# A change to a kernel

A Trainium2 kernel in raw Bass. Each change is traced through the code before it is run; then its result is given, and at the end why.

## The inputs

From the reference program:

~~~python
kernel_name = 'mk_decoder_postln_d2_seqx_r4_793a3d'
~~~

The reference program's inputs, by name, type and shape:

~~~text
x: float32 [16, 100, 256]
ctx_1024: float32 [16, 361, 256]
mask_BxS2_bf1: bool [16, 361]
L0_attn_Wq: float32 [256, 1024]
L0_attn_bq: float32 [1024]
L0_attn_Wk: float32 [256, 256]
L0_attn_bk: float32 [256]
L0_attn_Wv: float32 [256, 1024]
L0_attn_bv: float32 [1024]
L0_attn_sink_scalars: float32 [64, 1, 1]
L0_attn_v_nulls: float32 [64, 16]
L0_attn_Wo: float32 [256, 256]
L0_attn_bo: float32 [256]
L0_xattn_Wq: float32 [256, 256]
L0_xattn_bq: float32 [256]
L0_xattn_Wk: float32 [256, 256]
L0_xattn_bk: float32 [256]
L0_xattn_Wv: float32 [256, 256]
L0_xattn_bv: float32 [256]
L0_xattn_Wo: float32 [256, 256]
L0_xattn_bo: float32 [256]
L0_ffn_base_W: float32 [256, 256]
L0_ffn_base_b: float32 [256]
L0_ffn_disc_mu: float32 [8, 256]
L0_ffn_disc_sigma: float32 [8, 256]
L0_ffn_down_W: float32 [8, 256, 64]
L0_ffn_down_b: float32 [8, 64]
L0_ffn_up_W: float32 [8, 64, 256]
L0_ffn_up_b: float32 [8, 256]
L0_ffn_conv_W: float32 [8, 256, 256]
L0_ffn_conv_b: float32 [8, 256]
L1_attn_Wq: float32 [256, 256]
L1_attn_bq: float32 [256]
L1_attn_Wv: float32 [256, 256]
L1_attn_bv: float32 [256]
L1_attn_hyperplanes: float32 [17, 6]
L1_xattn_g_x: float32 [256]
L1_xattn_b_x: float32 [256]
L1_xattn_g_l: float32 [256]
L1_xattn_b_l: float32 [256]
L1_xattn_Wq: float32 [256, 1024]
L1_xattn_Wkv: float32 [256, 2048]
L1_xattn_Wout: float32 [1024, 256]
L1_xattn_g_o: float32 [256]
L1_xattn_b_o: float32 [256]
L1_ffn_Wr: float32 [256, 8]
L1_ffn_br: float32 [8]
L1_ffn_W1: float32 [8, 256, 1024]
L1_ffn_W2: float32 [8, 1024, 256]
~~~

## The kernel

This version passes the check below. Parts that the changes do not touch are left out, as marked.

~~~python
from contextlib import ExitStack
import concourse.bass as bass
import numpy as np
from concourse import mybir
F32 = mybir.dt.float32
U32 = mybir.dt.uint32
U8 = mybir.dt.uint8
BF16 = mybir.dt.bfloat16
ALU = mybir.AluOpType
ACT = mybir.ActivationFunctionType
AX = mybir.AxisListType.X
P = 128
NB, T, D = 16, 100, 256
KD = D // P
# ... lines 15 to 18 left out
SC = 361
EPS = 1e-5
# ... lines 21 to 23 left out
        self.eng, self.sem, self.per = eng, sem, per
    def start(self, i):
        self.base, self.n = i * self.per, 0
    def after(self, ins):
        ins.then_inc(self.sem, 1)
        self.n += 1
        self.eng.wait_ge(self.sem, self.base + self.n)
# ... lines 31 to 43 left out
    def sb(self, name, shape, dt=F32):
        return self.ctx.enter_context(self.nc.sbuf_tensor(f"{self.name}_{name}", shape, dt))
    def ps(self, name, shape):
        return self.ctx.enter_context(self.nc.psum_tensor(f"{self.name}_{name}", shape, F32))
    def sem(self, name):
        self.sems.append(self.nc.alloc_semaphore(f"{self.name}_{name}"))
        return self.sems[-1]
# ... lines 51 to 53 left out
    def want(self, name, shape, src, dt=F32):
        t = self.st.ctx.enter_context(self.st.nc.sbuf_tensor(f"{self.name}_{name}", shape, dt))
        self.pairs.append((t, src))
        return t
# ... lines 58 to 62 left out
    def wait(self, eng):
        eng.wait_ge(self.s_in, 16 * len(self.pairs))
# ... lines 65 to 79 left out
        first, last = isinstance(i, int) and i == 0, isinstance(i, int) and i == NB - 1
# ... lines 81 to 91 left out
        base = NB * len(self.fronts) + (NB - 1) * len(self.backs)
# ... lines 93 to 101 left out
        last = max(self.all.index(s) for s in self.fronts)
# ... lines 103 to 106 left out
def above(eng, sem, n):
    if not isinstance(n, int) or n > 0:
        eng.wait_ge(sem, n)
def over_batches(eng, body, apart=1):
# ... lines 111 to 116 left out
def parts(o):
    return [not isinstance(o, int) or 0 <= o + n < NB for n in (3, 2, 1, 0)]
# ... lines 119 to 126 left out
def self_attention(nc, X, ident, d, later):
# ... lines 128 to 130 left out
    with st:
        sb, ps, sem = st.sb, st.ps, st.sem
# ... lines 133 to 141 left out
        xs = sb("xs", [T, D])
        xT = sb("xT", [P, KD, T])
# ... lines 144 to 160 left out
        stats, mv, rs = sb("stats", [T, 6]), sb("mv", [T, 2]), sb("rs", [T, 2])
        eps = sb("eps", [T, 1])
        gap = sb("gap", [T, 1])
        pS = ps("pS", [P, 4, 512])
        pq = ps("pq", [P, 2, 512])
# ... lines 166 to 168 left out
        s_xs, s_xTp, s_xT = sem("xs_staged"), sem("xT_in_psum"), sem("xT_ready")
# ... lines 170 to 179 left out
        s_cTp, s_cT, s_y, s_yr = sem("ctxT_in_psum"), sem("ctxT_ready"), sem("y_in_psum"), sem("y_read")
        s_mv, s_rs, s_x = sem("ln_stats"), sem("ln_rstd"), sem("x_done")
        s_xb = sem("x_plus_bias")
# ... lines 183 to 186 left out
        with nc.Block() as block:
# ... lines 188 to 202 left out
                def x_turned(f):
                    pe.wait_ge(s_xs, f + 1)
                    above(pe, s_kT, f)
                    for k in range(KD):
                        last = nc.tensor.transpose(pk[:, k * T:(k + 1) * T], xs[:, k * P:(k + 1) * P],
                                                   ident[0:T, 0:T])
                    last.then_inc(s_xTp, 1)
# ... lines 210 to 345 left out
            def _(dv):
# ... lines 347 to 353 left out
                def k_roped(f):
# ... lines 355 to 362 left out
                    A = [ka[:, n].rearrange("p (h c) -> p h c", h=NH) for n in range(4)]
# ... lines 364 to 443 left out
                def normed(o):
                    dv.wait_ge(s_rs, o + 1)
                    nc.vector.tensor_scalar(X[0:T, o, :], y[:], mv[:, 0:1], rs[:, 1:2], ALU.subtract, ALU.mult)\
                        .then_inc(s_x, 1)
# ... lines 448 to 543 left out
                def rstd(o):
                    ac.wait_ge(s_mv, o + 1)
                    above(ac, s_x, o)
                    nc.scalar.activation(rs[:, 0:1], mv[:, 1:2], ACT.Ln, bias=eps[:, 0:1]).then_inc(s_a3, 1)
                    ac.wait_ge(s_a3, o + 1)
                    nc.scalar.activation(rs[:, 1:2], rs[:, 0:1], ACT.Exp, scale=-0.5).then_inc(s_rs, 1)
# ... lines 550 to 600 left out
            def _(po):
# ... lines 602 to 604 left out
                def q_roped(f):
# ... lines 606 to 611 left out
                    A = qa[:, :].rearrange("p (h c) -> p h c", c=DH // 2)
# ... lines 613 to 627 left out
                def body(o, par):
                    F, S, V, O = parts(o)
                    if O:
                        residual(o)
                    if F:
                        staged(o + 3)
                        q_roped(o + 3)
# ... lines 635 to 644 left out
def cross_attention(nc, X, ident, d, w, later):
# ... lines 646 to 654 left out
    NP = 4
    st = Stage(nc, "ca")
    with st:
        sb, ps, sem = st.sb, st.ps, st.sem
# ... lines 659 to 661 left out
        xs, xT = sb("xs", [T, D]), sb("xT", [P, KD, T])
# ... lines 663 to 674 left out
        stats, mv, rs, eps = sb("stats", [T, 6]), sb("mv", [T, 2]), sb("rs", [T, 2]), sb("eps", [T, 1])
        gap = sb("gap", [T, 1])
# ... lines 677 to 682 left out
        s_xs, s_qm = sem("xs_staged"), sem("q_masked")
        s_F, s_R = sem("side_filled"), sem("side_read")
# ... lines 685 to 687 left out
        s_xb, s_y, s_mv, s_ln, s_rs, s_x = (sem(n) for n in ("x_plus_bias", "y_ready", "ln_stats", "ln_log",
                                                             "ln_rstd", "x_done"))
        s_dv = sem("dve_chain")
        side = Side(SLOTS, s_F, s_R)
        with nc.Block() as block:
# ... lines 693 to 818 left out
            def _(dv):
                ch = Chain(dv, s_dv, 0)
                SET = 5
                def step(name, n, i, b):
# ... lines 823 to 830 left out
                    elif name in ("fv0", "fv1"):
                        dv.wait_ge(s_F, n + 1)
                        for c in ((0, 1) if name == "fv0" else (2,)):
                            ins = nc.vector.tensor_tensor(
# ... lines 835 to 838 left out
                    elif name == "bo":
# ... lines 840 to 843 left out
                        for q in range(2):
                            ins = nc.vector.tensor_tensor(
# ... lines 846 to 859 left out
                def normed(i):
                    dv.wait_ge(s_rs, i + 1)
                    nc.vector.tensor_scalar(X[0:T, i, :], y[:], mv[:, 0:1], rs[:, 1:2], ALU.subtract, ALU.mult)\
                        .then_inc(s_x, 1)
# ... lines 864 to 908 left out
            def _(ac):
                def step(name, n, i, b):
                    if name in ("fx", "bp"):
                        ac.wait_ge(s_F, n + 1)
                        dst = xT if name == "fx" else oT
                        nc.scalar.copy(dst[:, :, :].rearrange("p k t -> p (k t)"), pf[:, 0:KD * T]).then_inc(s_R, 1)
                    elif name in ("fc0", "fc1"):
                        ac.wait_ge(s_F, n + 1)
                        nc.scalar.copy(cT[:, int(name[-1]), :], pf[:, 0:SC]).then_inc(s_R, 1)
                    elif name in ("fk0", "fk1"):
                        e = int(name[-1])
                        ac.wait_ge(s_F, n + 1)
                        nc.scalar.activation(kT[b][:, e, :], pf[:, 0:SC], ACT.Identity, bias=bk[:, e:e + 1])\
                            .then_inc(s_R, 1)
                def rstd(i):
                    ac.wait_ge(s_mv, i + 1)
                    nc.scalar.activation(rs[:, 0:1], mv[:, 1:2], ACT.Ln, bias=eps[:, 0:1]).then_inc(s_ln, 1)
                    ac.wait_ge(s_ln, i + 1)
                    nc.scalar.activation(rs[:, 1:2], rs[:, 0:1], ACT.Exp, scale=-0.5).then_inc(s_rs, 1)
                def exps(i, m):
# ... lines 929 to 931 left out
                    for e in range(2):
                        ins = nc.scalar.activation(pr[m % NP][:, e, 0:SC], pS[0:T, 2 * (m % 2) + e, 0:SC], ACT.Exp,
                                                   bias=nm[m % 2][:, e:e + 1])
                    ins.then_inc(s_P, 1)
                def evac(n, quad, m):
                    ac.wait_ge(s_PTp, n + 1)
                    above(ac, s_AV, quad - 1)
                    nc.scalar.copy(pT[m % 4][:], pPT[:, :, 0:NC * T]).then_inc(s_PT, 1)
                def sums(i):
                    ac.wait_ge(s_AV, i * MQ + MQ)
                    nc.scalar.copy(avT[:, :, :].rearrange("p q t -> p (q t)"), pav[:, 0:4 * T]).then_inc(s_av, 1)
# ... lines 943 to 959 left out
                w.wait(ac)
# ... lines 961 to 971 left out
            def _(po):
                def stage(i):
                    if not isinstance(i, int) or i:
                        po.wait_ge(s_R, side.read_of(i - 1, "fx"))
                    nc.gpsimd.tensor_copy(xs[:], X[0:T, i, :]).then_inc(s_xs, 1)
                def residual(i, b):
                    nc.gpsimd.tensor_tensor(xb[b][:], X[0:T, i, :], bo[:], ALU.add).then_inc(s_xb, 1)
                def q_masked(i, b):
# ... lines 980 to 982 left out
                    for e in range(KD):
                        ins = nc.gpsimd.tensor_tensor(
                            qTm[b][:, e, :, :], qb[:, e, :].unsqueeze(1).broadcast_to([P, 2, T]),
                            odd[:, :].unsqueeze(2).broadcast_to([P, 2, T]), ALU.mult)
                    ins.then_inc(s_qm, 1)
# ... lines 988 to 993 left out
                w.wait(po)
                po.wait_ge(s_od, 1)
                q_masked(0, 0)
                ahead(1, 1)
                residual(0, 0)
                ahead(2, 0)
                residual(1, 1)
                ahead(3, 1)
                residual(2, 0)
                with po.Fori(0, (NB - 4) // 2) as j:
                    ahead(2 * j + 4, 0)
                    residual(2 * j + 3, 1)
                    ahead(2 * j + 5, 1)
                    residual(2 * j + 4, 0)
                po.wait_ge(s_x, NB - 2)
                residual(NB - 1, 1)
def adapter_operands(st, d):
# ... lines 1011 to 1017 stand in the diff
    w.wd = w.want("wd", [P, E, KD, R], d["L0_ffn_down_W"].rearrange("e (k p) n -> p e k n", p=P))
    w.wu = w.want("wu", [P, E, D], d["L0_ffn_up_W"].rearrange("e r n -> r e n"))
    w.bd = w.want("bd", [T, E, R], bcast(flat("L0_ffn_down_b"), T))
    w.bu = w.want("bu", [T, E, D], bcast(flat("L0_ffn_up_b"), T))
    w.bc = w.want("bc", [T, E, D], bcast(flat("L0_ffn_conv_b"), T))
# ... lines 1023 to 1029 stand in the diff
        wbT, wcT, wd, wu = w.wbT, w.wcT, w.wd, w.wu
        bd, bu, bc, bb = w.bd, w.bu, w.bc, w.bb
        sel, mu, sg = w.sel, w.mu, w.sg
# ... lines 1033 to 1060 stand in the diff
                sp.wait_ge(s_ix, 1)
                with nc.allow_non_contiguous_dma("16 indices to one row"):
                    sp.dma_start(ixr[:], ix[:, 0:1]).then_inc(s_ixr, 16)
                sp.wait_ge(s_ixr, 16)
            @block.tensor
# ... lines 1066 to 1087 stand in the diff
                n = 0
                for j, lhs in ((0, 1), (1, 0), (2, None)):
                    for k in range(KD):
                        a = ones[:, :] if lhs is None else momT[:, lhs * KD + k, :]
                        last = nc.tensor.matmul(pl[0:NB, 256:256 + E], a, tabT[:, j * KD + k, :],
# ... lines 1093 to 1248 stand in the diff
    w.wqT, w.wvT = (w.want(f"{n}T", [P, KD, D], rows(d[f"t_L1_attn_{n}"])) for n in ("Wq", "Wv"))
    w.bq, w.bv = w.want("bq", [P, KD], cols(d["L1_attn_bq"])), w.want("bv", [T, D], bcast(d["L1_attn_bv"], T))
    w.hmask = w.want("hmask", [P, HG], d["c_hmask"])
    w.hyp = w.want("hyp", [P, HG * NHP], d["t_hyperplanes"])
    w.hb = w.want("hb", [T, NHP], d["L1_attn_hyperplanes"][DH:DH + 1, :].broadcast_to([T, NHP]))
    w.pw = w.want("pw", [T, NH * NHP], d["c_pow2"])
    return w
def bucket_attention(nc, X, ident, d, w):
    NQ, HQ, NHP = 4, 4, 6
    NBK = 2 ** NHP
    SCALE = D ** -0.5
    SLOTS = [["fx"], ["fq"], ["fh"], ["fv", "bo"]]
    st = Stage(nc, "ba")
    with st:
        sb, ps, sem = st.sb, st.ps, st.sem
        wqT, wvT, bq, bv = w.wqT, w.wvT, w.bq, w.bv
        hmask, hyp, hb, pw = w.hmask, w.hyp, w.hb, w.pw
        xs, xT = sb("xs", [T, D]), sb("xT", [P, KD, T])
# ... lines 1267 to 1271 left out
        ones = sb("ones", [T, P], BF16)
        same = sb("same", [T, HQ, T])
        A = [sb(f"A{b}", [T, HQ, T]) for b in range(NQ)]
# ... lines 1275 to 1279 left out
        stats, mv, rs, eps = sb("stats", [T, 6]), sb("mv", [T, 2]), sb("rs", [T, 2]), sb("eps", [T, 1])
        gap = sb("gap", [T, 1])
# ... lines 1282 to 1286 left out
        s_xs, s_F, s_R = sem("xs_staged"), sem("side_filled"), sem("side_read")
# ... lines 1288 to 1290 left out
        s_mv, s_ln, s_rs, s_x = (sem(n) for n in ("ln_stats", "ln_log", "ln_rstd", "x_done"))
        s_dv, s_dq, s_df, s_pl = sem("setup_chain"), sem("quad_chain"), sem("step_chain"), sem("pool_chain")
        side = Side(SLOTS, s_F, s_R)
        with nc.Block() as block:
            @block.tensor
            def _(pe):
                def step(name, n, i, b):
                    if name == "fx":
                        pe.wait_ge(s_xs, i + 1)
# ... lines 1300 to 1323 left out
                    last.then_inc(s_F, 1)
# ... lines 1325 to 1381 left out
            def _(dv):
                SET = 5
                def step(name, n, i, b):
                    if name == "fq":
                        dv.wait_ge(s_F, n + 1)
                        for e in range(KD):
                            ins = nc.vector.tensor_scalar(qT[b][:, e, :], pf[:, e * T:(e + 1) * T], bq[:, e:e + 1],
# ... lines 1389 to 1420 left out
                def normed(i):
                    dv.wait_ge(s_rs, i + 1)
                    nc.vector.tensor_scalar(X[0:T, i, :], y[:], mv[:, 0:1], rs[:, 1:2], ALU.subtract, ALU.mult)\
                        .then_inc(s_x, 1)
# ... lines 1425 to 1470 left out
            def _(ac):
# ... lines 1472 to 1475 left out
                def rstd(i):
                    ac.wait_ge(s_mv, i + 1)
                    nc.scalar.activation(rs[:, 0:1], mv[:, 1:2], ACT.Ln, bias=eps[:, 0:1]).then_inc(s_ln, 1)
                    ac.wait_ge(s_ln, i + 1)
                    nc.scalar.activation(rs[:, 1:2], rs[:, 0:1], ACT.Exp, scale=-0.5).then_inc(s_rs, 1)
                def exps(i, m):
# ... lines 1482 to 1484 left out
                    for e in range(HQ):
                        ins = nc.scalar.activation(pr[m][:, e, :], A[m][:, e, :], ACT.Exp, bias=mx[m][:, e:e + 1])
# ... lines 1487 to 1491 left out
                def sums(i):
                    ac.wait_ge(s_AV, i * NQ + NQ)
                    nc.scalar.copy(avT[:, :, :].rearrange("p q t -> p (q t)"), pav[:, 0:NQ * T]).then_inc(s_av, 1)
# ... lines 1495 to 1559 left out
def latent_attention(nc, X, ident, d, w):
    DX = 64
    NE = NH * DX // P
    NC, SK = 4, SC + T
# ... lines 1564 to 1572 left out
        sb, ps, sem = st.sb, st.ps, st.sem
# ... lines 1574 to 1577 left out
        xs, cn = sb("xs", [T, D]), sb("cn", [P, 3, D])
# ... lines 1579 to 1587 left out
        xb, y0, y1, y2, y3 = (sb(n, [T, D]) for n in ("xb", "y0", "y1", "y2", "y3"))
        cst, cmv, crs = sb("cst", [P, 4, 6]), sb("cmv", [P, 4, 2]), sb("crs", [P, 2, 4])
        stats, mv, rs, eps = sb("stats", [T, 6]), sb("mv", [T, 2]), sb("rs", [T, 2]), sb("eps", [P, 1])
        gap = sb("gap", [T, 1])
# ... lines 1592 to 1596 left out
        s_xs, s_F, s_R = sem("xs_staged"), sem("side_filled"), sem("side_read")
# ... lines 1598 to 1601 left out
        s_xb, s_mv, s_ln, s_rs, s_x = (sem(n) for n in ("x_plus_bias", "ln_stats", "ln_log", "ln_rstd", "x_done"))
# ... lines 1603 to 1873 left out
                def rstd(i, r):
                    ac.wait_ge(s_mv, 2 * i + (r + 1))
                    nc.scalar.activation(rs[:, 0:1], mv[:, 1:2], ACT.Ln, bias=eps[0:T, 0:1]).then_inc(s_ln, 1)
                    ac.wait_ge(s_ln, 2 * i + (r + 1))
                    nc.scalar.activation(rs[:, 1:2], rs[:, 0:1], ACT.Exp, scale=-0.5).then_inc(s_rs, 1)
# ... lines 1879 to 1891 left out
                def sums(n, b, m):
                    ac.wait_ge(s_AV, n + 1)
                    nc.scalar.copy(oT[b][:, m, :], pav[:, m % 4, :]).then_inc(s_av, 1)
# ... lines 1895 to 1962 left out
    E = 8
# ... lines 1964 to 1968 left out
def routed_ffn(nc, X, ident, d, out, rows_in, rows_out, s_zero, w):
    E, F = 8, 1024
    KF = F // P
    st = Stage(nc, "rf")
    with st:
        sb, ps, sem = st.sb, st.ps, st.sem
# ... lines 1975 to 1982 left out
        with rt:
            wr, br, tri, ie, thr, blk = w.wr, w.br, w.tri, w.ie, w.thr, w.blk
            ones = rt.sb("ones", [T, T])
            xs, xT = rt.sb("xs", [T, D]), rt.sb("xT", [P, KD, T])
# ... lines 1987 to 1993 left out
            pt = rt.ps("pt", [P, 512])
            pl, pp = rt.ps("pl", [P, 512]), rt.ps("pp", [P, 512])
            s_xs, s_xTp, s_xT = rt.sem("xs_staged"), rt.sem("xT_in_psum"), rt.sem("xT_ready")
            s_l, s_lg, s_ex = rt.sem("logits_in_psum"), rt.sem("logits_ready"), rt.sem("exp_ready")
            s_oh, s_pp, s_ch = rt.sem("onehot_ready"), rt.sem("prefixes_in_psum"), rt.sem("dve_chain")
            with nc.Block() as block:
                @block.sync
                def _(sp):
                    for e in range(E):
                        sp.dma_start(w1[:, e], rows(d["L1_ffn_W1"][e])).then_inc(s_we[e], 16)
                        sp.dma_start(w2[:, e], rows(d["L1_ffn_W2"][e])).then_inc(s_we[e], 16)
# ... lines 2005 to 2024 left out
                def _(ac):
                    ac.wait_ge(s_lg, 1)
                    nc.scalar.activation(ex[:], lg[:], ACT.Exp, scale=-1.0).then_inc(s_ex, 1)
                    ac.wait_ge(s_ex, 1)
                @block.vector
                def _(dv):
# ... lines 2031 to 2061 left out
                    for s in (1, 2, 4, 8):
# ... lines 2063 to 2065 left out
                        src, n = dst, n + 1
# ... lines 2067 to 2069 left out
                    for s in (1, 2, 4):
                        dst = be[n % 2]
# ... lines 2072 to 2089 left out
                def _(po):
                    po.wait_ge(s_rt, 1)
                    po.wait_ge(s_zero, 16 * NBK)
                    for b in range(NB):
                        po.indirect_dma_start(rows_in[:, :], bass.IndirectOffsetOnAxis(ap=slot[:, b:b + 1], axis=0),
                                              X[0:T, b, :], None).then_inc(s_sc, 16)
                    po.wait_ge(s_sc, 16 * NB)
        bk = Stage(nc, "rb")
        with bk:
            xr = [bk.sb(f"xr{l}", [P, D]) for l in range(2)]
            xT = [bk.sb(f"xT{l}", [P, KD, P]) for l in range(2)]
# ... lines 2101 to 2105 left out
            s_st = [bk.sem(f"block_stored{l}") for l in range(2)]
            s_xTp, s_xT, s_h, s_g = (bk.sem(n) for n in ("xT_in_psum", "xT_ready", "h_in_psum", "gelu_ready"))
            s_gp, s_gT, s_y, s_yr = (bk.sem(n) for n in ("gT_in_psum", "gT_ready", "y_in_psum", "y_ready"))
            with nc.Block() as block:
# ... lines 2110 to 2123 left out
                def _(po):
                    def body(k, l, n):
                        above(po, s_xTp, k - 1)
                        po.dma_start(xr[l][:], rows_in[bass.ds(k * P, P), :]).then_inc(s_xr[l], 16)
                    for k in range(2):
                        body(k, k, 0)
                    with po.Fori(1, NBK // 2) as j:
                        body(2 * j, 0, j)
                        body(2 * j + 1, 1, j)
                @block.tensor
                def _(pe):
# ... lines 2135 to 2140 left out
                    def up(k, l, e):
# ... lines 2142 to 2156 left out
                    def down(k, e):
                        pe.wait_ge(s_gT, k + 1)
                        above(pe, s_yr, k)
                        for f in range(KF):
                            last = nc.tensor.matmul(py[:, 0:D], gT[:, f, :], w2[:, e, f, :],
                                                    start=f == 0, stop=f == KF - 1)
                        last.then_inc(s_y, 1)
                    def expert(k):
                        return pe.value_load(ebu[0:1, bass.ds(k, 1)], min_val=0, max_val=E - 1)
# ... lines 2166 to 2184 left out
                def _(ac):
                    def body(k):
                        ac.wait_ge(s_h, k + 1)
                        above(ac, s_gp, k)
                        nc.scalar.activation(g[:], ph[:, :, :].rearrange("p n c -> p (n c)"), ACT.Gelu).then_inc(s_g, 1)
                    body(0)
                    with ac.Fori(1, NBK) as k:
                        body(k)
# ... lines 2193 to 2223 left out
        with fn:
            y = fn.sb("y", [T, NB, D])
            st6, mv, rs, eps = fn.sb("st6", [T, NB, 6]), fn.sb("mv", [T, NB, 2]), fn.sb("rs", [T, 2, NB]), fn.sb("eps", [T, 1])
            s_ga, s_z, s_sm, s_mv = fn.sem("rows_gathered"), fn.sem("sums_ready"), fn.sem("stats_ready"), fn.sem("means_ready")
            s_ln, s_rs, s_x, s_out = fn.sem("log_ready"), fn.sem("rstd_ready"), fn.sem("x_done"), fn.sem("out_stored")
            s_gb = [fn.sem(f"gathered{b}") for b in range(4)]
            with nc.Block() as block:
                @block.gpsimd
                def _(po):
                    for b in range(NB):
                        po.indirect_dma_start(y[:, b, :], None, rows_out[:, :],
                                              bass.IndirectOffsetOnAxis(ap=slot[:, b:b + 1], axis=0))\
                            .then_inc(s_gb[b // 4], 16)
                @block.vector
                def _(dv):
                    nc.vector.memset(eps[:], EPS).then_inc(s_z, 1)
                    for b in range(NB):
                        if b % 4 == 0:
                            dv.wait_ge(s_gb[b // 4], 64)
                        nc.vector.scalar_tensor_tensor(out=X[0:T, b, :], in0=y[:, b, :], scalar=gate[:, b:b + 1],
                                                       in1=X[0:T, b, :], op0=ALU.mult, op1=ALU.add).then_inc(s_sm, 1)
                        if b:
                            dv.wait_ge(s_sm, b)
                            nc.vector.bn_stats(st6[:, b - 1, :], X[0:T, b - 1, :]).then_inc(s_mv, 1)
                    dv.wait_ge(s_sm, NB)
                    nc.vector.bn_stats(st6[:, NB - 1, :], X[0:T, NB - 1, :]).then_inc(s_mv, 1)
                    dv.wait_ge(s_mv, NB)
                    for b in range(NB):
                        nc.vector.bn_aggr(mv[:, b, :], st6[:, b, :]).then_inc(s_mv, 1)
                    dv.wait_ge(s_rs, 1)
                    for b in range(NB):
                        nc.vector.tensor_scalar(X[0:T, b, :], X[0:T, b, :], mv[:, b, 0:1], rs[:, 1, b:b + 1],
                                                ALU.subtract, ALU.mult).then_inc(s_x, 1)
                @block.scalar
                def _(ac):
                    ac.wait_ge(s_z, 1)
                    ac.wait_ge(s_mv, 2 * NB)
                    nc.scalar.activation(rs[:, 0, :], mv[:, :, 1], ACT.Ln, bias=eps[:, 0:1]).then_inc(s_ln, 1)
                    ac.wait_ge(s_ln, 1)
                    nc.scalar.activation(rs[:, 1, :], rs[:, 0, :], ACT.Exp, scale=-0.5).then_inc(s_rs, 1)
                @block.sync
                def _(sp):
                    o = out.rearrange("b t d -> t b d")
                    for b in range(0, NB, 4):
                        sp.wait_ge(s_x, b + 4)
                        sp.dma_start(o[:, b:b + 4, :], X[0:T, b:b + 4, :]).then_inc(s_out, 16)
                    sp.wait_ge(s_out, 16 * (NB // 4))
def build(nc, d, out):
# ... lines 2272 to 2274 left out
    with st:
        X = st.sb("X", [P, NB, D])
        ident, zero = st.sb("ident", [P, P]), st.sb("zero", [P, D])
        s_in = st.sem("x_loaded")
        s_z, s_zero = st.sem("zero_ready"), st.sem("rows_zeroed")
        with nc.Block() as block:
            @block.vector
            def _(dv):
                nc.vector.memset(zero[:], 0.0).then_inc(s_z, 1)
            @block.sync
            def _(sp):
                sp.dma_start(ident[:], d["c_ident"]).then_inc(s_in, 16)
                sp.dma_start(X[0:T, :, :], d["x"].rearrange("b t d -> t b d")).then_inc(s_in, 16)
                sp.wait_ge(s_z, 1)
                for k in range(NBK):
                    sp.dma_start(rows_in[k * P:(k + 1) * P, :], zero[:]).then_inc(s_zero, 16)
                sp.wait_ge(s_in, 32)
        route_in = router_operands(st, d)
        near = Stage(nc, "near")
        with near:
# ... lines 2295 to 2297 left out
            with far:
                latent_in = latent_operands(far, d)
                with mid:
                    adapter_in, bucket_in = adapter_operands(mid, d), bucket_operands(mid, d)
                    cross_attention(nc, X, ident, d, cross_in, (adapter_in, bucket_in, latent_in))
                    expert_adapter(nc, X, ident, d, adapter_in)
                    bucket_attention(nc, X, ident, d, bucket_in)
                latent_attention(nc, X, ident, d, latent_in)
        routed_ffn(nc, X, ident, d, out, rows_in, rows_out, s_zero, route_in)
def shape_constants():
    f = np.float32
    inv = (f(1.0) / (f(10000.0) ** (np.arange(0, DH, 2, dtype=f) / f(DH)))).astype(f)
    fr = (np.arange(T, dtype=f)[:, None] * inv[None, :]).astype(f)
    s, t = np.arange(T)[:, None], np.arange(T)[None, :]
    return {
        "c_cos": np.cos(fr).astype(f), "c_sin": np.sin(fr).astype(f),
# ... lines 2314 to 2320 stand in the diff
        "c_blocks": np.broadcast_to(np.arange(NBK, dtype=f)[None, :, None], (1, NBK, 8)).copy(),
        "c_ident": np.eye(P, dtype=f),
    }
def turned_weights(w):
    t = {f"t_{n}": np.swapaxes(np.asarray(w[n]), -1, -2)
         for n in ("L0_xattn_Wq", "L0_xattn_Wk", "L0_xattn_Wv", "L0_xattn_Wo", "L0_ffn_conv_W", "L0_ffn_base_W",
                   "L1_attn_Wq", "L1_attn_Wv")}
    h = np.asarray(w["L1_attn_hyperplanes"])
    t["t_hyperplanes"] = np.zeros((P, HG * h.shape[1]), h.dtype)
    for g in range(HG):
        t["t_hyperplanes"][g * DH:(g + 1) * DH, g * h.shape[1]:(g + 1) * h.shape[1]] = h[0:DH]
    return t
def kernel(**inputs):
    import concourse.bacc as bacc
    from concourse.bass_utils import run_bass_kernel_spmd
    nc = bacc.Bacc("TRN2", target_bir_lowering=False, num_devices=1)
# ... lines 2337 to 2347 left out
~~~

## The check

Each version is built for the chip and then run in the instruction-level simulator with its race detector on. The run must end, and the outputs must be finite and agree with the reference within bounds. A version can fail by a data race, a semaphore race, a deadlock, NaN or inf, wrong values, a read of memory that it has not written, or a refusal by the build. The simulator fills memory that was never written with NaN and refuses most reads of bytes that still belong to an earlier tile.

## Change 1, to the kernel above

~~~diff
--- before.py
+++ after.py
@@ -1011,7 +1011,7 @@
     E, R = 8, 64
     flat = lambda n: d[n].rearrange("e r -> (e r)")
     w = Operands(st, "ea")
-    w.sel = w.want("sel", [T, NB, NB], d["c_sel"])
+    w.sel = w.want("sel", [T, 4, 32], d["c_sel"])
     w.mu, w.sg = w.want("mu", [E, D], d["L0_ffn_disc_mu"]), w.want("sg", [E, D], d["L0_ffn_disc_sigma"])
     w.wcT = w.want("wcT", [P, E, KD, D], d["t_L0_ffn_conv_W"].rearrange("e (k p) n -> p e k n", p=P))
     w.wbT = w.want("wbT", [P, KD, D], rows(d["t_L0_ffn_base_W"]))
@@ -1023,7 +1023,8 @@
     w.bb = w.want("bb", [T, D], bcast(d["L0_ffn_base_b"], T))
     return w
 def expert_adapter(nc, X, ident, d, w):
-    E, R = 8, 64
+    E, R, NL = 8, 64, 4
+    NQ = NB // NL
     st = Stage(nc, "ea")
     with st:
         sb, ps, sem = st.sb, st.ps, st.sem
@@ -1033,28 +1034,22 @@
         xsq = sb("xsq", [T, NB, D])
         tab = sb("tab", [E, 3, D])
         tabT = sb("tabT", [P, 3 * KD, E])
-        mom, momT = sb("mom", [NB, 2 * D]), sb("momT", [P, 2 * KD, NB])
+        mom, momT = sb("mom", [P, 2 * D]), sb("momT", [P, 2 * KD, NB])
         ones = sb("ones", [P, NB])
         nl, top = sb("nl", [NB, E]), sb("top", [NB, E])
         ix, ixr = sb("ix", [NB, E], U32), sb("ixr", [1, NB], U32)
-        xs = [sb(f"xs{l}", [T, D]) for l in range(2)]
-        xT = [sb(f"xT{l}", [P, KD, T]) for l in range(2)]
-        hn = [sb(f"hn{l}", [T, P]) for l in range(2)]
-        hT = [sb(f"hT{l}", [P, T]) for l in range(2)]
-        an = [sb(f"an{l}", [T, D]) for l in range(2)]
-        aT = [sb(f"aT{l}", [P, KD, T]) for l in range(2)]
-        y0 = [sb(f"y0{l}", [T, D]) for l in range(2)]
-        y = [sb(f"y{l}", [T, D]) for l in range(2)]
-        stats = [sb(f"stats{l}", [T, 6]) for l in range(2)]
-        mv = [sb(f"mv{l}", [T, 2]) for l in range(2)]
-        rs = [sb(f"rs{l}", [T, 2]) for l in range(2)]
+        xT, aT = ([sb(f"{n}{l}", [P, KD, T]) for l in range(NL)] for n in ("xT", "aT"))
+        hn, hT = [sb(f"hn{l}", [T, P]) for l in range(NL)], [sb(f"hT{l}", [P, T]) for l in range(NL)]
+        an, xc, y = ([sb(f"{n}{l}", [T, D]) for l in range(NL)] for n in ("an", "xc", "y"))
+        stats, mv, rs = ([sb(f"{n}{l}", [T, m]) for l in range(NL)] for n, m in (("stats", 6), ("mv", 2), ("rs", 2)))
         eps = sb("eps", [T, 1])
-        gap = sb("gap", [T, 1])
-        pt = [ps(f"pt{l}", [P, 512]) for l in range(2)]
-        pm, pl = ps("pm", [P, 512]), ps("pl", [P, 512])
+        gap = sb("gap", [T, NL])
+        pt, pc = [ps(f"pt{l}", [P, 512]) for l in range(NL)], [ps(f"pc{l}", [P, 512]) for l in range(NL)]
+        pm, pl, pq = pc[0], pc[1], pc[2]
         s_sq, s_tab, s_tabT, s_tabTr = sem("squares_ready"), sem("tables_ready"), sem("tablesT_in_psum"), sem("tablesT_read")
         s_m, s_mr, s_mT, s_mTr = sem("moments_in_psum"), sem("moments_read"), sem("momentsT_in_psum"), sem("momentsT_read")
         s_l, s_ix, s_ixr, s_dv = sem("losses_in_psum"), sem("indices_ready"), sem("indices_in_a_row"), sem("setup_chain")
+        s_bc = sem("biases_summed")
         with nc.Block() as block:
             @block.sync
             def _(sp):
@@ -1066,22 +1061,23 @@
             def _(pe):
                 w.wait(pe)
                 for part, src in ((0, X), (1, xsq)):
-                    if part:
-                        pe.wait_ge(s_sq, 1)
-                    for b in range(NB):
-                        last = nc.tensor.matmul(pm[0:NB, part * D:(part + 1) * D], sel[:, b, :], src[0:T, b, :],
-                                                start=b == 0, stop=b == NB - 1)
+                    for q in range(NQ):
+                        if part and q % 2 == 0:
+                            pe.wait_ge(s_sq, q // 2 + 1)
+                        for j in range(4):
+                            last = nc.tensor.matmul(pm[32 * j:32 * j + 32, part * D:(part + 1) * D], sel[:, q, :],
+                                                    src[0:T, 4 * q + j, :], start=q == 0, stop=q == NQ - 1)
+                    if not part:
+                        pe.wait_ge(s_tab, 1)
+                        for j in range(3):
+                            for k in range(KD):
+                                turned = nc.tensor.transpose(pl[:, (j * KD + k) * E:(j * KD + k + 1) * E],
+                                                             tab[:, j, k * P:(k + 1) * P], ident[0:E, 0:E])
+                        turned.then_inc(s_tabT, 1)
                 last.then_inc(s_m, 1)
-                pe.wait_ge(s_tab, 1)
-                for j in range(3):
-                    for k in range(KD):
-                        last = nc.tensor.transpose(pl[:, (j * KD + k) * E:(j * KD + k + 1) * E],
-                                                   tab[:, j, k * P:(k + 1) * P], ident[0:E, 0:E])
-                last.then_inc(s_tabT, 1)
                 pe.wait_ge(s_mr, 1)
                 for k in range(2 * KD):
-                    last = nc.tensor.transpose(pm[:, k * NB:(k + 1) * NB], mom[:, k * P:(k + 1) * P],
-                                               ident[0:NB, 0:NB])
+                    last = nc.tensor.transpose(pq[:, k * P:(k + 1) * P], mom[:, k * P:(k + 1) * P], ident[:, :])
                 last.then_inc(s_mT, 1)
                 pe.wait_ge(s_mTr, 1)
                 pe.wait_ge(s_tabTr, 1)
@@ -1093,156 +1089,196 @@
                                                 start=n == 0, stop=n == 3 * KD - 1)
                         n += 1
                 last.then_inc(s_l, 1)
+            @block.gpsimd
+            def _(po):
+                w.wait(po)
+                for l in range(NL):
+                    nc.gpsimd.memset(hn[l][:, R:P], 0.0)
+                nc.gpsimd.tensor_tensor(bc[:], bc[:], bb[:, :].unsqueeze(1).broadcast_to([T, E, D]), ALU.add)\
+                    .then_inc(s_bc, 1)
+                po.wait_ge(s_bc, 1)
             @block.vector
             def _(dv):
                 ch = Chain(dv, s_dv, 0)
                 ch.base, ch.n = 0, 0
-                nc.vector.tensor_tensor(xsq[:], X[0:T, :, :], X[0:T, :, :], ALU.mult).then_inc(s_sq, 1)
-                nc.vector.memset(eps[:], EPS)
-                nc.vector.memset(ones[:], 1.0)
-                for l in range(2):
-                    nc.vector.memset(hn[l][:, R:P], 0.0)
                 w.wait(dv)
                 ch.after(nc.vector.tensor_tensor(sg[:], sg[:], sg[:], ALU.mult))
                 ch.after(nc.vector.reciprocal(tab[:, 0, :], sg[:]))
                 ch.after(nc.vector.tensor_tensor(sg[:], mu[:], tab[:, 0, :], ALU.mult))
                 ch.after(nc.vector.tensor_scalar(tab[:, 1, :], sg[:], -2.0, None, ALU.mult))
+                nc.vector.memset(eps[:], EPS)
+                nc.vector.memset(ones[:], 1.0)
                 nc.vector.tensor_tensor(tab[:, 2, :], mu[:], sg[:], ALU.mult).then_inc(s_tab, 1)
-                dv.wait_ge(s_m, 1)
-                nc.vector.tensor_scalar(mom[:], pm[0:NB, :], 1.0 / T, None, ALU.mult).then_inc(s_mr, 1)
+                h = NB // 2
+                for q in range(2):
+                    nc.vector.tensor_tensor(xsq[:, q * h:(q + 1) * h, :], X[0:T, q * h:(q + 1) * h, :],
+                                            X[0:T, q * h:(q + 1) * h, :], ALU.mult).then_inc(s_sq, 1)
                 dv.wait_ge(s_tabT, 1)
                 nc.vector.tensor_copy(tabT[:, :, :].rearrange("p j e -> p (j e)"), pl[:, 0:3 * KD * E])\
                     .then_inc(s_tabTr, 1)
+                dv.wait_ge(s_m, 1)
+                nc.vector.tensor_scalar(mom[:], pm[:, :], 1.0 / T, None, ALU.mult).then_inc(s_mr, 1)
                 dv.wait_ge(s_mT, 1)
-                nc.vector.tensor_copy(momT[:, :, :].rearrange("p j e -> p (j e)"), pm[:, 0:2 * KD * NB])\
-                    .then_inc(s_mTr, 1)
-                ch.after(nc.vector.tensor_tensor(bc[:], bc[:], bb[:, :].unsqueeze(1).broadcast_to([T, E, D]), ALU.add))
+                for k in range(2 * KD):
+                    ins = nc.vector.tensor_copy(
+                        momT[:, k, :].rearrange("p (q j) -> p q j", j=4),
+                        pq[:, k * P:(k + 1) * P].rearrange("p (j q) -> p q j", j=4)[:, 0:NQ, :])
+                ins.then_inc(s_mTr, 1)
                 dv.wait_ge(s_l, 1)
                 ch.after(nc.vector.tensor_scalar(nl[:], pl[0:NB, 256:256 + E], -1.0, None, ALU.mult))
                 ch.after(nc.vector.max(top[:], nl[:]))
                 nc.vector.max_index(ix[:], top[:], nl[:]).then_inc(s_ix, 1)
                 dv.wait_ge(s_ix, 1)
-        pc = [ps(f"pc{l}", [P, 512]) for l in range(2)]
-        def over_pairs(eng, body):
-            body(-1)
-            with eng.Fori(0, NB // 2 - 1) as t:
-                body(t)
-            body(NB // 2 - 1)
-        def parts(t):
-            return [not isinstance(t, int) or t < NB // 2 - 1, not isinstance(t, int) or t >= 0]
-        s_xs = [sem(f"xs_staged{l}") for l in range(2)]
-        s_F = [sem(f"step_filled{l}") for l in range(2)]
-        s_R = [sem(f"step_read{l}") for l in range(2)]
-        s_ch = [sem(f"ln_chain{l}") for l in range(2)]
-        s_mv, s_ln, s_rs, s_x = ([sem(f"{n}{l}") for l in range(2)] for n in ("ln_stats", "ln_log", "ln_rstd", "x_done"))
-        NS = 6
+        s_xp, s_xT, s_dp, s_hn = sem("xT_in_psum"), sem("xT_ready"), sem("down_in_psum"), sem("down_ready")
+        s_hp, s_hT, s_up, s_an = sem("hT_in_psum"), sem("hT_ready"), sem("up_in_psum"), sem("up_ready")
+        s_ap, s_aT, s_yp, s_y = sem("aT_in_psum"), sem("aT_ready"), sem("conv_in_psum"), sem("y_ready")
+        s_xc, s_st, s_mv, s_ln, s_rs, s_x = (sem(n) for n in ("x_plus_bias", "ln_sums", "ln_stats", "ln_log",
+                                                               "ln_rstd", "x_done"))
+        def expert(eng, n):
+            return eng.value_load(ixr[0:1, n:n + 1], min_val=0, max_val=E - 1)
         with nc.Block() as block:
             @block.gpsimd
             def _(po):
-                def body(t):
-                    if parts(t)[0]:
-                        for l in range(2):
-                            above(po, s_F[l], NS * t + 1)
-                            nc.gpsimd.tensor_copy(xs[l][:], X[0:T, 2 * t + (l + 2), :]).then_inc(s_xs[l], 1)
-                over_pairs(po, body)
+                for n in range(NB):
+                    above(po, s_y, n - NL + 1)
+                    nc.gpsimd.tensor_tensor(xc[n % NL][:], X[0:T, n, :], bc[:, expert(po, n), :], ALU.add)\
+                        .then_inc(s_xc, 1)
             @block.tensor
             def _(pe):
-                def body(t):
-                    if not parts(t)[0]:
-                        return
-                    e = [pe.value_load(ixr[0:1, bass.ds(2 * t + (l + 2), 1)], min_val=0, max_val=E - 1)
-                         for l in range(2)]
-                    for s in range(NS):
-                        for l in range(2):
-                            if s == 0:
-                                pe.wait_ge(s_xs[l], t + 2)
-                            above(pe, s_R[l], NS * t + (NS + s))
-                            if s == 0:
-                                for k in range(KD):
-                                    last = nc.tensor.transpose(pt[l][:, k * T:(k + 1) * T], xs[l][:, k * P:(k + 1) * P],
-                                                               ident[0:T, 0:T])
-                            elif s == 1:
-                                for k in range(KD):
-                                    last = nc.tensor.matmul(pt[l][0:T, 256:256 + R], xT[l][:, k, :], wd[:, e[l], k, :],
-                                                            start=k == 0, stop=k == KD - 1)
-                            elif s == 2:
-                                last = nc.tensor.transpose(pt[l][:, 384:384 + T], hn[l][:, :], ident[0:T, 0:T])
-                            elif s == 3:
-                                last = nc.tensor.matmul(pt[l][0:T, 0:D], hT[l][0:R, :], wu[0:R, e[l], :],
-                                                        start=True, stop=True)
-                            elif s == 4:
-                                for k in range(KD):
-                                    last = nc.tensor.transpose(pt[l][:, 256 + k * T:256 + (k + 1) * T],
-                                                               an[l][:, k * P:(k + 1) * P], ident[0:T, 0:T])
-                            else:
-                                for k in range(KD):
-                                    last = nc.tensor.matmul(pc[l][0:T, 0:D], aT[l][:, k, :], wcT[:, e[l], k, :],
-                                                            start=False, stop=k == KD - 1)
-                            last.then_inc(s_F[l], 1)
-                        if s in (1, 3):
-                            for k in range(KD):
-                                nc.tensor.matmul(pc[s // 2][0:T, 0:D], xT[s // 2][:, k, :], wbT[:, k, :],
-                                                 start=k == 0, stop=False)
-                over_pairs(pe, body)
+                def x_turned(n):
+                    for k in range(KD):
+                        last = nc.tensor.transpose(pt[n % NL][:, k * T:(k + 1) * T], X[0:T, n, k * P:(k + 1) * P],
+                                                   ident[0:T, 0:T])
+                    last.then_inc(s_xp, 1)
+                def down(n, e):
+                    pe.wait_ge(s_xT, n + 1)
+                    for k in range(KD):
+                        last = nc.tensor.matmul(pt[n % NL][0:T, 256:256 + R], xT[n % NL][:, k, :], wd[:, e, k, :],
+                                                start=k == 0, stop=k == KD - 1)
+                    last.then_inc(s_dp, 1)
+                def h_turned(n):
+                    pe.wait_ge(s_hn, n + 1)
+                    nc.tensor.transpose(pt[n % NL][:, 384:384 + T], hn[n % NL][:, :], ident[0:T, 0:T]).then_inc(s_hp, 1)
+                def base(n):
+                    for k in range(KD):
+                        nc.tensor.matmul(pc[n % NL][0:T, 0:D], xT[n % NL][:, k, :], wbT[:, k, :],
+                                         start=k == 0, stop=False)
+                def up(n, e):
+                    pe.wait_ge(s_hT, n + 1)
+                    nc.tensor.matmul(pt[n % NL][0:T, 0:D], hT[n % NL][0:R, :], wu[0:R, e, :], start=True, stop=True)\
+                        .then_inc(s_up, 1)
+                def a_turned(n):
+                    pe.wait_ge(s_an, n + 1)
+                    for k in range(KD):
+                        last = nc.tensor.transpose(pt[n % NL][:, 256 + k * T:256 + (k + 1) * T],
+                                                   an[n % NL][:, k * P:(k + 1) * P], ident[0:T, 0:T])
+                    last.then_inc(s_ap, 1)
+                def conv(n, e):
+                    pe.wait_ge(s_aT, n + 1)
+                    for k in range(KD):
+                        last = nc.tensor.matmul(pc[n % NL][0:T, 0:D], aT[n % NL][:, k, :], wcT[:, e, k, :],
+                                                start=False, stop=k == KD - 1)
+                    last.then_inc(s_yp, 1)
+                for l in range(NL):
+                    x_turned(l)
+                for q in range(NQ):
+                    lanes = range(q * NL, (q + 1) * NL)
+                    e = [expert(pe, n) for n in lanes]
+                    for n in lanes:
+                        down(n, e[n % NL])
+                    for n in lanes:
+                        h_turned(n)
+                        above(pe, s_y, n - NL + 1)
+                        base(n)
+                    for n in lanes:
+                        up(n, e[n % NL])
+                    for n in lanes:
+                        a_turned(n)
+                    for n in lanes:
+                        conv(n, e[n % NL])
+                        if n + NL < NB:
+                            x_turned(n + NL)
             @block.scalar
             def _(ac):
-                def body(t):
-                    front, tail = parts(t)
-                    for s in (0, 2, 4):
-                        for l in range(2):
-                            if not front:
-                                continue
-                            ac.wait_ge(s_F[l], NS * t + (NS + s + 1))
-                            if s == 2:
-                                nc.scalar.activation(hT[l][0:R, :], pt[l][0:R, 384:384 + T], ACT.Relu)\
-                                    .then_inc(s_R[l], 1)
-                            else:
-                                o, dst = (0, xT[l]) if s == 0 else (256, aT[l])
-                                nc.scalar.copy(dst[:, :, :].rearrange("p k t -> p (k t)"),
-                                               pt[l][:, o:o + KD * T]).then_inc(s_R[l], 1)
-                        for l in range(2):
-                            if s == 0 and tail:
-                                ac.wait_ge(s_mv[l], t + 1)
-                                nc.scalar.activation(rs[l][:, 0:1], mv[l][:, 1:2], ACT.Ln, bias=eps[:, 0:1])\
-                                    .then_inc(s_ln[l], 1)
-                                ac.wait_ge(s_ln[l], t + 1)
-                                nc.scalar.activation(rs[l][:, 1:2], rs[l][:, 0:1], ACT.Exp, scale=-0.5)\
-                                    .then_inc(s_rs[l], 1)
+                def x_read(n):
+                    ac.wait_ge(s_xp, n + 1)
+                    nc.scalar.copy(xT[n % NL][:, :, :].rearrange("p k t -> p (k t)"), pt[n % NL][:, 0:KD * T])\
+                        .then_inc(s_xT, 1)
+                def h_read(n):
+                    ac.wait_ge(s_hp, n + 1)
+                    nc.scalar.activation(hT[n % NL][0:R, :], pt[n % NL][0:R, 384:384 + T], ACT.Relu).then_inc(s_hT, 1)
+                def a_read(n):
+                    ac.wait_ge(s_ap, n + 1)
+                    nc.scalar.copy(aT[n % NL][:, :, :].rearrange("p k t -> p (k t)"), pt[n % NL][:, 256:256 + KD * T])\
+                        .then_inc(s_aT, 1)
+                def rstd(n):
+                    l = n % NL
+                    ac.wait_ge(s_mv, n + 1)
+                    nc.scalar.activation(rs[l][:, 0:1], mv[l][:, 1:2], ACT.Ln, bias=eps[:, 0:1]).then_inc(s_ln, 1)
+                    ac.wait_ge(s_ln, n + 1)
+                    nc.scalar.activation(rs[l][:, 1:2], rs[l][:, 0:1], ACT.Exp, scale=-0.5).then_inc(s_rs, 1)
                 nc.scalar.preload_act_table_set("natural_log_exp_and_others")
-                over_pairs(ac, body)
+                for l in range(NL):
+                    x_read(l)
+                for q in range(NQ):
+                    lanes = range(q * NL, (q + 1) * NL)
+                    for n in lanes:
+                        h_read(n)
+                    for n in lanes:
+                        if q:
+                            rstd(n - NL)
+                    for n in lanes:
+                        a_read(n)
+                    for n in lanes:
+                        if n + NL < NB:
+                            x_read(n + NL)
+                for n in range(NB - NL, NB):
+                    rstd(n)
             @block.vector
             def _(dv):
-                def body(t):
-                    front, tail = parts(t)
-                    if front:
-                        e = [dv.value_load(ixr[0:1, bass.ds(2 * t + (l + 2), 1)], min_val=0, max_val=E - 1)
-                             for l in range(2)]
-                        for l in range(2):
-                            dv.wait_ge(s_F[l], NS * t + (NS + 2))
-                            nc.vector.tensor_tensor(hn[l][:, 0:R], pt[l][0:T, 256:256 + R], bd[:, e[l], :], ALU.add)\
-                                .then_inc(s_R[l], 1)
-                    if tail:
-                        for l in range(2):
-                            dv.wait_ge(s_rs[l], t + 1)
-                            nc.vector.tensor_scalar(X[0:T, 2 * t + l, :], y[l][:], mv[l][:, 0:1], rs[l][:, 1:2],
-                                                    ALU.subtract, ALU.mult).then_inc(s_x[l], 1)
-                    if not front:
-                        return
-                    for l in range(2):
-                        dv.wait_ge(s_F[l], NS * t + (NS + 4))
-                        nc.vector.tensor_tensor(an[l][:], pt[l][0:T, 0:D], bu[:, e[l], :], ALU.add).then_inc(s_R[l], 1)
-                    for l in range(2):
-                        dv.wait_ge(s_F[l], NS * t + (NS + 6))
-                        nc.vector.tensor_tensor(y0[l][:], pc[l][0:T, 0:D], bc[:, e[l], :], ALU.add).then_inc(s_R[l], 1)
-                        dv.wait_ge(s_R[l], NS * t + (NS + 6))
-                        nc.vector.tensor_tensor(y[l][:], y0[l][:], X[0:T, 2 * t + (l + 2), :], ALU.add)\
-                            .then_inc(s_ch[l], 1)
-                        dv.wait_ge(s_ch[l], 2 * t + 3)
-                        nc.vector.bn_stats(stats[l][:], y[l][:]).then_inc(s_ch[l], 1)
-                        dv.wait_ge(s_ch[l], 2 * t + 4)
-                        nc.vector.memset(gap[:], 0.0)
-                        nc.vector.bn_aggr(mv[l][:], stats[l][:]).then_inc(s_mv[l], 1)
-                over_pairs(dv, body)
+                def down_read(n, e):
+                    dv.wait_ge(s_dp, n + 1)
+                    nc.vector.tensor_tensor(hn[n % NL][:, 0:R], pt[n % NL][0:T, 256:256 + R], bd[:, e, :], ALU.add)\
+                        .then_inc(s_hn, 1)
+                def up_read(n, e):
+                    dv.wait_ge(s_up, n + 1)
+                    nc.vector.tensor_tensor(an[n % NL][:], pt[n % NL][0:T, 0:D], bu[:, e, :], ALU.add).then_inc(s_an, 1)
+                def conv_read(n):
+                    dv.wait_ge(s_yp, n + 1)
+                    dv.wait_ge(s_xc, n + 1)
+                    nc.vector.tensor_tensor(y[n % NL][:], pc[n % NL][0:T, 0:D], xc[n % NL][:], ALU.add)\
+                        .then_inc(s_y, 1)
+                def sums(n):
+                    dv.wait_ge(s_y, n + 1)
+                    nc.vector.bn_stats(stats[n % NL][:], y[n % NL][:]).then_inc(s_st, 1)
+                def means(n):
+                    dv.wait_ge(s_st, n + 1)
+                    nc.vector.memset(gap[:, n % NL:n % NL + 1], 0.0)
+                    nc.vector.bn_aggr(mv[n % NL][:], stats[n % NL][:]).then_inc(s_mv, 1)
+                def normed(n):
+                    dv.wait_ge(s_rs, n + 1)
+                    nc.vector.tensor_scalar(X[0:T, n, :], y[n % NL][:], mv[n % NL][:, 0:1], rs[n % NL][:, 1:2],
+                                            ALU.subtract, ALU.mult).then_inc(s_x, 1)
+                for q in range(NQ + 1):
+                    lanes = range(q * NL, (q + 1) * NL)
+                    if q < NQ:
+                        e = [expert(dv, n) for n in lanes]
+                        for n in lanes:
+                            down_read(n, e[n % NL])
+                    if q:
+                        for n in lanes:
+                            sums(n - NL)
+                        for n in lanes:
+                            means(n - NL)
+                    if q < NQ:
+                        for n in lanes:
+                            up_read(n, e[n % NL])
+                    if q:
+                        for n in lanes:
+                            normed(n - NL)
+                    if q < NQ:
+                        for n in lanes:
+                            conv_read(n)
 def bucket_operands(st, d):
     NHP = 6
     w = Operands(st, "ba")
@@ -2314,7 +2350,7 @@
         "c_causal": np.where(s <= t, 0.0, -BIG).astype(f),
         "c_hmask": (np.arange(P)[:, None] // DH == np.arange(HG)[None, :]).astype(f),
         "c_odd": (np.arange(P)[:, None] // DH % 2 == np.arange(2)[None, :]).astype(f),
-        "c_sel": np.broadcast_to(np.eye(NB, dtype=f), (T, NB, NB)).copy(),
+        "c_sel": np.broadcast_to(np.eye(4, 32, dtype=f), (T, 4, 32)).copy(),
         "c_pow2": np.tile((2.0 ** np.arange(6)).astype(f), (T, NH)),
         "c_tri": (s < t).astype(f), "c_experts": np.broadcast_to(np.arange(8, dtype=f), (T, NB, 8)).copy(),
         "c_thresholds": np.broadcast_to(P * np.arange(NTH, dtype=f), (T, 8, NTH)).copy(),
~~~

### Trace

1. The hunks in order.
- `w.sel` and `c_sel` become `[T, 4, 32]`.
- Constants `NL = 4` and `NQ = 4` appear.
- `mom` becomes `[P, 2 * D]`. Every lane buffer goes from 2 to 4 copies, `xs` and `y0` vanish, and `xc` is new.
- `pt` and `pc` take four banks each, with `pm, pl, pq = pc[0], pc[1], pc[2]`.
- The PE setup sums moments in column tiles and turns `tab` between the two parts.
- Pool now clears `hn` and sums `bc`. DVE setup is reordered.
- The main block is unrolled over 16 batches, with one semaphore per stage in place of `s_F` and `s_R`.

2. Moments. `sel[:, q, :]` is `[100, 32]` with ones in column q, so `pm[32 * j:32 * j + 32, ...]` gains batch 4q+j in row 32j+q. Rows 32j+4 to 32j+31 get zeros, so all 128 partitions of `pm` are written. Do the four open groups disturb each other? `start=q == 0` clears a bank × quadrant, and each j owns one quadrant, so each group keeps its own bits. The start of part 1 clears bits of columns 0:256 too, but not data, and part 0 is finished by then. The Trainium skill's PSUM page says exactly that only bits are cleared.

3. Is a column tile at partition 96 legal? The skill's TensorE page allows outputs at `32j:32j+32` with starts 0/32/64/96. K=100 starts at partition 0, so there is a single row tile, and different column tiles may share a bank. Whether the builder derives the tile position from the output is not visible in these lines; the four starts are legal in hardware.

4. Squares. Part 1 waits `s_sq` ≥ 1 at q=0, covering batches 0..7, and ≥ 2 at q=2, covering 8..15. DVE squares `h = 8` batches per increment, and q=1 uses batches 4..7. These match.

5. Tables. PE waits `s_tab`, which DVE raises before the squares, so no cycle forms with `s_sq`. `ones` and `eps` are set before that increment on the same FIFO engine, so the later matmul on `ones` is covered. The transposes fill 48 columns of `pl` (bank pc[1]). DVE reads them after `s_tabT` while PE writes pc[0], a different bank. PE writes `pl` again only after `s_tabTr`. The `Chain` count runs 4, then 5 and 6, and nothing depended on the removed `bc` step.

6. Turning `mom`. DVE reads `pm[:, :]` after `s_m` and PE then waits `s_mr`. Four 128×128 transposes fill `pq`, 512 columns, exactly one bank. The copy views column 32j+q as (q, j), keeps q in 0..3 and lands at 4q+j in `momT[:, k, :]`. Source and destination are both `[128, 4, 4]`. For batch 6 (q=1, j=2) source column 65 goes to index 6. Only the fourth copy increments `s_mTr`, but DVE is strict FIFO, so the other three are done. k=0,1 are means and k=2,3 squares, as `lhs * KD + k` expects.

7. Pool setup. It waits for operands, clears `hn[l][:, R:P]` for four lanes, and adds `bb` into `bc` in place. Both are SBUF operands, legal for Pool. Who reads `bc` before the sum ends? Only Pool's second block, behind `po.wait_ge(s_bc, 1)` and the block end. Each core finishes its memsets before its share of the `bc` instruction, so `hn` is covered also.

8. Pool main loop. n=4 waits `s_y` ≥ 1, n=15 waits ≥ 12, so `xc[n % 4]` is rewritten only after `conv_read(n-4)`. `expert(po, n)` reads `ixr`, landed before the first block ended. X[n] is overwritten by `normed(n)`, which sits behind `conv_read(n)` and its `s_xc` wait.

9. Bank `pt[l]`, traced for n=0 then n=4:
- `x_turned(0)` writes, ACT reads, and `down(0)` waits `s_xT` 1.
- DVE reads 256:320, and `h_turned(0)` waits `s_hn` 1.
- ACT reads 384:484, and `up(0)` waits `s_hT` 1.
- DVE reads 0:256, and `a_turned(0)` waits `s_an` 1.
- ACT reads 256:456, and `conv(0)` waits `s_aT` 1. `x_turned(4)` follows it.

So PE never writes the bank while a reader is in it. Column ends 484 and 456 fit in 512.

10. Bank `pc[l]`. `base(n)` follows `above(pe, s_y, n - NL + 1)`. For n=4 that is ≥ 1, after `conv_read(0)` finished; for n=12 it is ≥ 9. `conv(n)` accumulates with `start=False`, and no other start touches that bank in between, since everything else goes to `pt`. At n=0..3 start clears the bits, so any setup contents in columns 0:256 of the rows written are overwritten, not added to.

11. SBUF lane reuse.
- `x_read(4)` rewrites `xT[0]` after `s_xp` ≥ 5, behind `base(0)` and `down(0)` in PE order.
- `a_read(4)` comes after `a_turned(4)`, behind `conv(0)`. `h_read(4)` is behind `up(0)`.
- `down_read(4)` rewrites `hn[0]` after `down(4)`, behind `h_turned(0)`. `up_read(4)` is behind `a_turned(0)`.
- `rs[0]`: ACT's `rstd(4)` waits `s_mv` ≥ 5, raised by `means(4)`, which is behind `normed(0)` on DVE.
- `mv[0]`: `means(4)` is behind `normed(0)`, which waited on `s_rs`, itself after the Ln read.
- `y[0]`: `conv_read(4)` issues after `normed(0)` on the same FIFO.

12. Same-engine read-after-write on DVE: `sums` waits `s_y` n+1 and `means` waits `s_st` n+1. On ACT, Exp waits `s_ln` n+1. `normed` waits `s_rs`. None is left bare.

13. Does any cycle of waits arise?
- In q=1 ACT runs h_read(4..7) before rstd(0..3), so PE's `up(4)` is not blocked.
- DVE runs down_read(4..7), then sums and means 0..3, none needing ACT's rstd; these free rstd.
- `up_read(4)` needs `up(4)`, and then `normed(0)` needs `s_rs` 1, already reachable. a_read(4) follows.
- In the last trip DVE q=4 handles 12..15, and ACT's final loop gives rstd(12..15).
- Increments total 16 on each stage semaphore, so every wait can be met.

14. Operands and space. `conv_read` has one PSUM input and one SBUF input, which is allowed. PSUM is 4 + 4 banks, exactly eight; no other live PSUM tensor appears in the printed outer stages. Lane buffers go from about 13.2 KB to 22.3 KB per partition. Operand totals of other stages are left out, but the growth is near 9 KB. Python names resolve: `expert`, `xc`, `s_bc` and `pq` are all defined, and no use of `over_pairs` or the old `parts` remains in the new text.

15. Weighing. Nothing traced leads to a failure. The riskiest new access is the moment matmul into quadrant tiles with one bank shared, closed by `start=q == 0` acting per quadrant; next is `base(n)` into `pc[n % NL]`, closed by `above(pe, s_y, n - NL + 1)`. The remaining doubt lies with a build refusal over the tile at 96, registers for unrolled `value_load`, or space. The forecast is that the version passes.

Verdict before the run: it passes the check (chance of passing: 83 in 100).

### Result

The version failed with a data race.

~~~text
RaceCondition: Single-core race (core 0)
WRITE(ea_y0) without proper synchronization with prior op READ(ea_y0) which is DVE instruction #1236, but this WRITE is only synchronized with DVE instructions through #1235.
Prior Instruction I-6033 : DVE TensorScalarPtr wait:S[ea_ln_rstd]>=1 out=[dt.float32@io_X_set:[[4096, 100], [1, 256]]] in=[dt.float32@ea_y0_set:[[256, 100], [1, 256]], dt.float32@ea_mv0_set:[[2, 100], [1, 1]], dt.float32@ea_rs0_set+1:[[2, 100], [1, 1]]] op0=AluOpType.subtract reverse0=False op1=AluOpType.mult reverse1=False apply_transpose=False is_tensor_scalar_addr=False is_scalar_tensor_tensor=False is_tensor_tensor_scan=False negate_second_output=False  update:S[ea_x_done]++1
Current Instruction I-6042 : DVE TensorTensor wait:S[ea_x_plus_bias]>=5 out=[dt.float32@ea_y0_set:[[256, 100], [1, 256]]] in=[dt.float32@ea_pc0_set:[[512, 100], [1, 256]], dt.float32@ea_xc0_set:[[256, 100], [1, 256]]] op=AluOpType.add  update:S[ea_y_ready]++1
~~~

## Trying a fix

The message names a write-after-read race on `ea_y0` inside DVE. The prior instruction, waiting for `ea_ln_rstd` >= 1, is `normed(0)`, numbered #1236. The current one, waiting for `ea_x_plus_bias` >= 5, is `conv_read(4)`, ordered only through #1235. Recounted, `s_yp` >= 5 follows PE's waits up to `s_an` 8, so it covers `up_read(7)`, the instruction just before `normed(0)`. Nothing after that waits on `s_x`. Step 11 of the trace took issue order on the DVE queue for completion. The change's `conv_read`, which now writes `y[n % NL]` directly where `y0` stood between, set this off. The repair must supply completion of `normed(n - NL)` before `y` is rewritten. A wait in `conv_read` covers all lanes. The `mv`, `stats` and `rs` rewrites follow later completion waits.

~~~diff
--- before.py
+++ after.py
@@ -1246,4 +1246,5 @@
                 def conv_read(n):
                     dv.wait_ge(s_yp, n + 1)
+                    above(dv, s_x, n - NL + 1)
                     dv.wait_ge(s_xc, n + 1)
                     nc.vector.tensor_tensor(y[n % NL][:], pc[n % NL][0:T, 0:D], xc[n % NL][:], ALU.add)\
~~~

For n=4 the new wait asks `s_x` >= 1, which `normed(0)` raises; for n=15 it asks >= 12, raised by `normed(11)`. Both were issued earlier on DVE, so no cycle forms, and n below 4 adds no wait. Increments beyond the counted one come later on the same engine, as `s_y` already has them before `sums`. No space is added. A second race hidden behind this one is the main risk, and a small one. Chance of passing: 90 in 100.

The patched version passed the check.

The run confirms that ordering `conv_read(n)` behind the completion of `normed(n - NL)` ends the reported race and that no other race hid behind it; the patched version was not run on a chip. The wait cures the fault for the check. All of change 1 stays.

## Why change 1 failed

The rule comes from the message: a DVE write needs a wait or an explicit drain behind the earlier DVE read of the same bytes. Before the change, `y0` was written first, and the wait on `s_R[l]` for that write stood before the write of `y`.

A chip is likely unharmed. The skill's VectorE page measures a read after a write, removed by one intervening DVE op. Here a write follows a read, with three DVE instructions between.

On a chip. Only the checker objects to this; by the code and the pages no harm to the result on a chip follows (not run).

The trace in hindsight. Step 11 went wrong at "`y[0]`: `conv_read(4)` issues after `normed(0)` on the same FIFO". It named no wait. Following `s_yp` back would have ended at `an`, written by `up_read`, and DVE issues `up_read` before `normed`. A search for waits on `s_x` in the new block finds none in the failing version.

In the removed code, `dv.wait_ge(s_R[l], NS * t + (NS + 6))` observed a DVE instruction later than `normed`. Removing `y0` removed that wait with it.

Step 12 holds within its scope, reads after writes; the reported pair is a write after a read, which it did not examine. The `mv[0]` line of step 11 also leaned on queue order, but there `sums(4)` waits `s_y` >= 5, raised after `normed(0)`, which does close it.

Step 14's lane totals are both slightly low: two old lanes of 6648 bytes make 13296, and four new lanes of 5624 bytes make 22496. Its space conclusion stands.

To carry over. When a change merges two DVE steps and drops an intermediate buffer, list the waits that went with it. For each reused buffer, follow the remaining waits back to a completion at or after the last read, on the engine that did the read, because for a DVE write after a DVE read this detector does not accept queue order alone.
